# A change to a kernel

A Trainium2 kernel in raw Bass. Each change is traced through the code before it is run; then its result is given, and at the end why.

## The inputs

From the reference program:

~~~python
kernel_name = 'mk_seq_preln_d2_jaxref_r8_37e264'
~~~

The reference program's inputs, by name, type and shape:

~~~text
L0_attn_x: float32 [4, 1024, 128]
L0_attn_proj_w: float32 [2, 128, 512]
L0_attn_proj_b: float32 [2, 512]
L0_attn_reto_w: float32 [2, 128, 128]
L0_attn_reto_b: float32 [2, 128]
L0_attn_ln1_g: float32 [2, 128]
L0_attn_ln1_b: float32 [2, 128]
L0_attn_ln2_g: float32 [2, 128]
L0_attn_ln2_b: float32 [2, 128]
L0_attn_ffn1_w: float32 [2, 128, 512]
L0_attn_ffn1_b: float32 [2, 512]
L0_attn_ffn2_w: float32 [2, 512, 128]
L0_attn_ffn2_b: float32 [2, 128]
L0_attn_lnf_g: float32 [128]
L0_attn_lnf_b: float32 [128]
L0_ffn_centroids: float32 [8, 128]
L0_ffn_ln_g: float32 [128]
L0_ffn_ln_b: float32 [128]
L0_ffn_w1: float32 [8, 128, 512]
L0_ffn_b1: float32 [8, 512]
L0_ffn_w2: float32 [8, 512, 128]
L0_ffn_b2: float32 [8, 128]
L1_attn_wqk: float32 [128, 128]
L1_attn_bqk: float32 [128]
L1_attn_gamma: float32 [2, 128]
L1_attn_beta: float32 [2, 128]
L1_attn_wv: float32 [128, 128]
L1_attn_bv: float32 [128]
L1_attn_rel_bias: float32 [32]
L1_ffn_rw1: float32 [128, 512]
L1_ffn_rb1: float32 [512]
L1_ffn_rw2: float32 [512, 8]
L1_ffn_rb2: float32 [8]
L1_ffn_W1: float32 [8, 128, 512]
L1_ffn_b1: float32 [8, 512]
L1_ffn_W2: float32 [8, 512, 128]
L1_ffn_b2: float32 [8, 128]
~~~

## The kernel

This version passes the check below. Parts that the changes do not touch are left out, as marked.

~~~python
from contextlib import ExitStack
import numpy as np
import concourse.bass as bass
from concourse import mybir
F32 = mybir.dt.float32
I32 = mybir.dt.int32
U32 = mybir.dt.uint32
ALU = mybir.AluOpType
ACT = mybir.ActivationFunctionType
AX = mybir.AxisListType
P = 128
NB = 4
SEQ = 1024
TPS = SEQ // P
NT = NB * TPS
NG = NT // 4
TOK = NT * P
# ... lines 18 to 21 left out
CAP = TOK // NE
# ... lines 23 to 26 left out
BLOCKS = 2 * NT + NE
# ... lines 28 to 38 left out
def pack(inputs):
    columns = [np.asarray(inputs[name])[part].reshape(n, P).T for name, part, n in COLUMNS]
    rows = [np.asarray(inputs[name])[part].reshape(1, n) for name, part, n in REPEATED]
    return {"vectors": np.concatenate(columns, 1), "repeated": np.concatenate(rows, 1)}
def constants():
    head_gamma = 1.0 - 2.0 ** (-5.0 - np.arange(16, dtype=np.float64))
    g = np.repeat(head_gamma, 8)
    n = np.arange(SEQ, dtype=np.float64)
    p = np.arange(P)
    decay_q = g[:, None] ** n[None]
    decay_k = g[:, None] ** -n[None]
    slot = (p // 8) % 4
    m = p % SUB
    chunk = np.arange(SEQ // SUB)
    decay_rows = g[None, None, :] ** -(chunk[None, :, None] * SUB + m[:, None, None])
    decay_rows = decay_rows * (p[:, None, None] // SUB == slot[None, None, :])
    slot_rows = (p[:, None] // SUB == slot[None]).astype(np.float64)
    causal = (np.tile(np.arange(SUB), 4)[None] >= m[:, None]).astype(np.float64)
    slot_mask = (slot[:, None] == np.arange(4)[None]).astype(np.float64)
    quad_mask = (p[:, None] // 32 == np.arange(4)[None]).astype(np.float64)
    ident = np.eye(P)
    order = np.tile(8.0 - np.arange(8), (P, 1))
    small = np.concatenate([ident, causal, slot_rows, slot_mask, quad_mask, order], 1)
    d = np.maximum(np.arange(-P + 1, SEQ), 0)
    large = 16 + (np.log(np.maximum(d, 1) / 16) / np.log(8) * 16 + 1e-9).astype(int)
    bucket = np.where(d < 16, d, np.minimum(large, 31))
    onehot = (np.arange(32)[:, None] == bucket[None])
    onehot = np.concatenate([onehot, np.zeros((32, 1))], 1)
    dig, part = p // 8, p % 8
    steps = np.array([4096, 256, 16, 1])
    digit_hot = (dig[:, None] == np.arange(16)[None]).astype(np.float64)
    before = np.cumsum(steps) - steps
    thr = 1 + dig[:, None] * steps[None] - before[None]
    earlier = ((dig[:, None] == dig[None]) & (part[:, None] < part[None])).astype(np.float64)
# ... lines 73 to 80 stand in the diff
        "decay_rows": decay_rows.reshape(P, -1).astype(f), "small": small.astype(f),
        "onehot": onehot.astype(f), "search": search.astype(f), "dispatch": dispatch.astype(f),
    }
def after(n):
    return n + 1 + CREDIT
def mega_kernel(nc, w, out):
    with ExitStack() as ctx:
        def sb(name, shape, dt=F32):
            return ctx.enter_context(nc.sbuf_tensor(name, shape, dt))
        def sem(name):
            return ctx.enter_context(nc.semaphore(name))
        X = sb("X", [P, NT, P])
        R = sb("R", [P, NT, P])
        small = sb("small", [P, 400])
        ident, causal, slot_rows = small[:, 0:128], small[:, 128:256], small[:, 256:384]
        slot_mask, quad_mask = small[:, 384:388], small[:, 388:392]
        order = small[:, 392:400]
        ones_row = sb("ones_row", [1, P])
        zeros = sb("zeros", [P, P])
        vectors = sb("vectors", [P, sum(n for _, _, n in COLUMNS)])
        repeated = sb("repeated", [P, sum(n for _, _, n in REPEATED)])
        def packed(buf, table):
            views, c = [], 0
            for _, _, n in table:
                views.append(buf[:, c:c + n])
                c += n
            return views
        (proj_bc, ffn1_b, ln1_g, ln1_b, ln2_g, ln2_b, moe_b1, moe_g, moe_b, centroids, bqk, gamma, beta,
         rb1, top_b1) = packed(vectors, COLUMNS)
# ... lines 110 to 127 left out
        arena = sb("arena", [P, TOK])
        keys_hi = decay_rows[:].rearrange("p c f -> p (c f)").rearrange("p (e f) -> p e f", e=NE)
        keys_lo = arena[:].rearrange("p (e f) -> p e f", e=NE)
        search = sb("search", [P, 158])
        digit_hot, thr_const, earlier = search[:, 0:16], search[:, 16:20], search[:, 20:148]
        part_hot, own_code, own_base = search[:, 148:156], search[:, 156:157], search[:, 157:158]
        score = sb("score", [P, NE, NT])
        key = decay_q[:].bitcast(U32).rearrange("p (a n) -> p a n", a=4)
        key_f, key_t = [decay_k[:, 512 * j:512 * (j + 1)].rearrange("p (a n) -> p a n", a=4) for j in range(2)]
        cols = sb("cols", [P, 16])
        holds = sb("holds", [P, 16])
        failing = sb("failing", [P, 64])
        slots = sb("slots", [P, NT], U32)
        keys_d = nc.dram_tensor("keys_d", (2, NE, NT, P), F32).ap()
        routed_d = nc.dram_tensor("routed_d", (TOK, P), F32).ap()
        moe_d = nc.dram_tensor("moe_d", (TOK, P), F32).ap()
        wqk, wv = sb("wqk", [P, P]), sb("wv", [P, P])
        bv_row = sb("bv_row", [1, P])
        rel_bias = sb("rel_bias", [32, 1])
        rel_rows = sb("rel_rows", [32, P])
        toeplitz = sb("toeplitz", [P, SEQ])
        qT_all = moe_w1[:].rearrange("p e n -> p (e n)")
        kT_all = moe_w2[:].rearrange("p e f n -> p (e f n)")
        v_all = R
        bias_d = nc.dram_tensor("bias_d", (P, SEQ + P), F32).ap()
        rw1 = sb("rw1", [P, 512])
        rw2 = sb("rw2", [P, FF, NE])
        top_b2 = sb("top_b2", [NE, P])
        top_w1 = decay_rows[:].rearrange("p (e f) n -> p e (f n)", e=NE)
        top_w2 = arena[:].rearrange("p (e f n) -> p e f n", e=NE, f=FF)
        logits = score[:].rearrange("p a b -> p (a b)").rearrange("p (t e) -> p t e", e=NE)
        gates = sb("gates", [P, NT, NE])
# ... lines 160 to 170 stand in the diff
        rstd = sb("rstd", [P, 2, 4])
        mhalf, eps4 = sb("mhalf", [P, 4]), sb("eps4", [P, 4])
        xn = sb("xn", [P, 2, 512])
        xT = sb("xT", [P, 2, 512])
        x_rows = sb("x_rows", [P, 2, 4, 4, SUB])
        qs, ks = sb("qs", [P, P]), sb("ks", [P, P])
        q_quads = sb("q_quads", [P, 2, 4, 4, SUB])
        k_slots = sb("k_slots", [P, 2, 4, 4, SUB])
        gate_x = sb("gate_x", [P, 2, P])
        kv = sb("kv", [P, 2, 4, 256])
        probs = sb("probs", [P, 4, P])
        snap = sb("snap", [P, 4, P])
        ret = sb("ret", [P, 2, P])
        hid = sb("hid", [P, 2, FF, 512])
        routed = [b[:].rearrange("p u s g n -> p u (s g n)")[:, u, :] for b in (q_quads, k_slots) for u in range(2)]
        onehot = hid[0:32].rearrange("p u f n -> p (u f n)")[:, 0:SEQ + P]
        dist_bias = hid[:].rearrange("p u f n -> p (u f n)")[:, 2048:2048 + SEQ + P]
        rows512 = hid[:].rearrange("p u f n -> p (u f) n")
        hi_left, lo_left, free, code, chosen, scan, tie, scan_tie = [rows512[:, j, :] for j in range(8)]
        above, junk, zeros512 = xT[:, 0, :], xT[:, 1, :], xn[:, 0, :]
        COUNT = 4
        _, gelu_sb, recip_sb, w_sb = [rows512[:, 2 * j:2 * j + 2, :] for j in range(4)]
        z_sb = [rows512[:, 0, :], rows512[:, 1, :], xn[:, 0, :]]
        av_sb = xT
        w1_now, w2_now = [kT_all[:, 2048 * j:2048 * (j + 1)].rearrange("p (k n) -> p k n", k=4) for j in range(2)]
        block_x = x_rows[:, 0].rearrange("p s c n -> p s (c n)")
        block_y = x_rows[:, 1].rearrange("p s c n -> p s (c n)")
        block_xT = q_quads[:, 0, 0:2].rearrange("p s g n -> p s (g n)")
        b1_now = k_slots[:, 0, 0, 0, 0:16].rearrange("p (k f) -> p k f", k=4)
        bias_sums = qT_all
        second = decay_rows
        halves = [rows512[:, j, 256 * i:256 * (i + 1)] for j in (2, 3, 4) for i in range(2)]
        mask, second_hot, totals, running, slot_of, product = halves
        def by_tile(ap):
            return ap.rearrange("p (t e) -> p t e", e=NE)
        def by_expert(ap):
            return ap.rearrange("p (e t) -> p e t", e=NE)
        line = rows512[:, 5, :]
        starts, tokens_of, blocks_i, blocks_of, block_ends, shift_of = [line[:, 8 * i:8 * i + 8] for i in range(6)]
        slot_f, slot_row, slot_block, top_slots, row_i, block_i, top_gates = [line[:, 64 * i:64 * i + 64] for i in range(1, 8)]
        top_slots, row_i, block_i, blocks_i = [x.bitcast(U32) for x in (top_slots, row_i, block_i, blocks_i)]
        row_hot = rows512[:, 6, :].rearrange("p (k n) -> p k n", k=4)
        block_hot = rows512[:, 7, 0:4 * BLOCKS].rearrange("p (k n) -> p k n", k=4)
# ... lines 214 to 220 stand in the diff
        ps_xt = psum[0][:, 0:128]
        ps_y = psum[5][:, 0:128]
        ps_gate = psum[7][:, 0:128]
        ps_fm = psum[1]
        ps_kv = psum2[:, :].rearrange("p (s c) -> p s c", s=4)
        ps_sc = psum[4][:, :].rearrange("p (s c) -> p s c", s=4)
        ps_o = psum[5][:, :].rearrange("p (s g n) -> p s g n", s=4, g=4)
        ps_st = psum[6][:, 0:128]
        ps_t4 = psum[0]
        ps_h = [psum[1], psum[4], psum[5], psum[6]]
        ps_y4 = psum[7]
        ps_sim = [psum[1], psum[4], psum[5]]
        ps_av = [psum[6], psum[7]]
        ps_rank, ps_total, ps_token = psum[1][:, 0:256], psum[1][:, 256:512], psum[4][:, 0:BLOCKS]
        ps_bx, ps_bh, ps_by = psum[0][:, 0:P], [psum[1], psum[4]], [psum[5][:, 0:P], psum[6][:, 0:P]]
        ps_gT, ps_gb = psum2[0:NE, 0:512], psum2[:, 512:1024]
        def YT(h, u):
            return R[:].rearrange("p (g t) d -> p g (t d)", t=4)[:, 2 * h + u, :]
        names = {}
        def counter(name, engine):
            s = sem(name)
            names.setdefault(engine, []).append(s)
            return s
        loaded = {phase: sem(f"loaded_{phase}") for phase in ("x0", "x", "bias", "retention", "decays", "ffn", "moe", "rest")}
        passed = sem("passed")
        stored = sem("stored")
        const_ok = sem("const_ok")
        ln_stats = counter("ln_stats", "dve")
        ln_moments = counter("ln_moments", "dve")
# ... lines 250 to 342 left out
        hot_ok = counter("hot_ok", "dve")
        hot_used = counter("hot_used", "pe")
        tokens_ok = sem("tokens_ok")
        block_in = [sem(f"block_in{k}") for k in range(4)]
        block_t = counter("block_t", "pe")
# ... lines 348 to 352 left out
        block_y_sb = counter("block_y_sb", "dve")
        block_out = [sem(f"block_out{k}") for k in range(4)]
        back = [sem(f"back{g}") for g in range(NG)]
# ... lines 356 to 359 left out
        DIAG = [i for i, x in enumerate(UNITS) if x[3] == P * x[2]]
        ENDS = [i for i, x in enumerate(UNITS) if x[2] == 4 * x[1] + 3]
# ... lines 362 to 367 left out
        def ln_begin(dve, tiles, k, u):
            for j, t in enumerate(tiles):
# ... lines 370 to 381 left out
        def ln_end(dve, tiles, outs, k, u):
            dve.wait_ge(ln_rstd, after(k))
            for j, (t, o) in enumerate(zip(tiles, outs)):
                last = nc.vector.tensor_scalar(o, t, mv[:, u, j, 0:1], rstd[:, u, j:j + 1],
                                               ALU.subtract, ALU.mult)
# ... lines 387 to 400 left out
        def _(sp):
            def load(phase, dst, src):
                sp.dma_start(dst, src, allow_slow_non_contiguous=True).then_inc(loaded[phase], 16)
# ... lines 404 to 429 left out
            load("rest", dispatch[:], w["dispatch"])
            sp.wait_ge(bias_ok, 3)
            sp.dma_start(bias_d, dist_bias).then_inc(bias_out, 16)
            sp.wait_ge(bias_out, 16)
            sp.dma_start(toeplitz[:], bass.AP(bias_d.tensor, P - 1, [[SEQ + P - 1, P], [1, SEQ]])).then_inc(bias_in, 16)
            sp.wait_ge(key_ok, 3)
            sp.dma_start(keys_d.rearrange("h (a e) t n -> (e t) (h a) n", a=2), key_t).then_inc(key_out, 16)
            sp.wait_ge(key_out, 16)
            for e in range(NE - 1):
                for h, keys in enumerate((keys_hi, keys_lo)):
                    src = keys_d[h, e].rearrange("(q t) n -> q (t n)", q=8).unsqueeze(0).to_broadcast([16, 8, 512])
                    sp.dma_start(keys[:, e, :], src).then_inc(key_in[e], 16)
            sp.wait_ge(slots_ok, 2)
            sp.dma_start(top_w1, w["L1_ffn_W1"].rearrange("e k n -> k e n")).then_inc(late, 16)
            sp.dma_start(top_w2, w["L1_ffn_W2"].rearrange("e (f k) n -> k e f n", k=P)).then_inc(late, 16)
            sp.wait_ge(scattered, 16 * NT)
            def rows_of(t, e):
                return t[CAP * e:CAP * (e + 1), :].rearrange("(t p) d -> p t d", p=P)
            for e in range(NE + 3):
                if e < NE:
                    if e >= 4:
                        sp.wait_ge(moe_stored[e % 4], 16 * (e // 4))
                    sp.dma_start(routed[e % 4].rearrange("p (t d) -> p t d", t=4),
                                 rows_of(routed_d, e)).then_inc(routed_in[e % 4], 16)
                d = e - 3
                if d >= 0:
                    sp.wait_ge(moe_out, d + 1)
                    sp.dma_start(rows_of(moe_d, d),
                                 routed[d % 4].rearrange("p (t d) -> p t d", t=4)).then_inc(moe_stored[d % 4], 16)
            for g in range(NG):
# ... lines 460 to 470 stand in the diff
                             X[:, 4 * g:4 * g + 4, :]).then_inc(stored, 16)
            sp.wait_ge(stored, 16 * NG)
        @block.tensor
        def _(pe):
            for s in names["pe"]:
                pe.sem_inc(s, CREDIT)
            pe.wait_ge(const_ok, 4)
            inputs_in(pe, "bias")
            pe.wait_ge(rel_ok, 1)
            for j, (c0, n) in enumerate(((0, 512), (512, 512), (1024, P))):
                m = nc.tensor.matmul(psum[(0, 1, 4)[j]][0:P, 0:n], rel_rows[:], onehot[:, c0:c0 + n], start=True, stop=True)
            m.then_inc(bias_ps, 1)
            pe.wait_ge(bias_ok, 3)
            inputs_in(pe, "retention")
            def transpose_tile(T, u, lnk):
                pe.wait_ge(ln_out, after(lnk))
                pe.wait_ge(xt_sb, after(T - 1))
                nc.tensor.transpose(ps_xt, xn[:, u, 0:P], ident).then_inc(xt_ps, 1)
            def project(T, u, l):
                pe.wait_ge(xt_sb, after(T))
                pe.wait_ge(qk_sb, after(T - 1))
                x = x_rows[:, u, :, 0, :]
                for c in range(2):
                    last = nc.tensor.matmul(ps_fm[:, c * P:(c + 1) * P], proj_w[:, l, c * P:(c + 1) * P], x,
                                            start=True, stop=True)
                last.then_inc(fm_ps, 1)
                pe.wait_ge(gate_sb, after(T - 1))
                nc.tensor.matmul(ps_gate, proj_w[:, l, 3 * P:4 * P], x, start=True, stop=True).then_inc(gate_ps, 1)
            def project_kv(T, u, l):
# ... lines 500 to 577 left out
            for l in range(LAYERS):
# ... lines 579 to 585 left out
                with pe.Fori(1, NB - 1) as b:
# ... lines 587 to 596 left out
                with pe.Fori(0, NG // 2 - 1) as h:
# ... lines 598 to 610 left out
            with pe.Fori(0, NG // 2) as h:
# ... lines 612 to 618 left out
            with pe.Fori(0, NE - 1) as e:
# ... lines 620 to 679 left out
            with pe.Fori(0, NG // 2 - 1) as h:
# ... lines 681 to 744 left out
            with pe.Fori(0, NG // 2 - 1) as h:
# ... lines 746 to 750 left out
            nc.tensor.matmul(ps_rank, before_in_tile, mask, start=True, stop=True)
            nc.tensor.matmul(ps_total, all_ones, mask, start=True, stop=True).then_inc(rank_ps, 1)
            pe.wait_ge(gates_ok, 1)
            for g in range(NG):
# ... lines 755 to 759 left out
                for i in range(NE * g, NE * (g + 1)):
                    pe.wait_ge(hot_ok, after(i))
                    nc.tensor.matmul(ps_token, row_hot[:, i % 4, :], block_hot[:, i % 4, :], start=i == 0,
# ... lines 763 to 769 left out
            def block_transpose(h, k):
# ... lines 771 to 773 left out
                nc.tensor.transpose(ps_bx, block_x[:, k, :], ident).then_inc(block_t, 1)
# ... lines 775 to 783 left out
            def block_result(h, k):
                b, u = 4 * h + k, k % 2
                pe.wait_ge(block_h_sb, after(b))
                pe.wait_ge(block_y_sb, after(b - 2))
                for f in range(FF):
                    m = nc.tensor.matmul(ps_by[u], rows512[:, u, P * f:P * (f + 1)], w2_now[:, k, P * f:P * (f + 1)],
# ... lines 790 to 801 left out
            with pe.Fori(0, BLOCKS // 4 - 1) as h:
                four_blocks(h)
            four_blocks(BLOCKS // 4 - 1, last=True)
        @block.scalar
        def _(act):
# ... lines 807 to 809 left out
            def copy_xt(T, u, l):
                act.wait_ge(xt_ps, after(T))
                act.wait_ge(kv_ps, after(T - 2))
                src = ps_xt.rearrange("p (s m) -> p s m", s=4).unsqueeze(2).to_broadcast([P, 4, 4, SUB])
# ... lines 814 to 845 left out
            for l in range(LAYERS):
# ... lines 847 to 850 left out
                with act.Fori(0, NB - 1) as b:
# ... lines 852 to 859 left out
                with act.Fori(0, NG // 2 - 1) as h:
# ... lines 861 to 864 left out
            with act.Fori(0, NG // 2) as h:
# ... lines 866 to 887 left out
            def silus(h, u, left=NG):
# ... lines 889 to 892 left out
                nc.scalar.activation(rows512[:, u, :], ps_h[2 * u][:, :], ACT.Silu, bias=bqk[:, 0:1]).then_inc(z_ready, 1)
# ... lines 894 to 896 left out
            with act.Fori(0, NG // 2 - 1) as h:
# ... lines 898 to 932 left out
            copy_top(0, 0)
            with act.Fori(0, NG // 2 - 1) as h:
                for u in range(2):
                    router_relu(h, u)
            for u in range(2):
                router_relu(NG // 2 - 1, u, left=2 - u)
            act.wait_ge(shift_ok, 1)
            nc.scalar.activation(route[:, 3].rearrange("p t e -> p (t e)"), route[:, 2].rearrange("p t e -> p (t e)"),
                                 ACT.Exp).then_inc(exp_ok, 1)
            for g in range(NG):
                u = g % 2
                act.wait_ge(gate_t, after(g))
                act.wait_ge(gate_b, after(g - 2))
                nc.scalar.activation(gatesT[:, u, :], ps_gT, ACT.Copy).then_inc(gate_T, 1)
                act.wait_ge(gate_b, after(g))
                nc.scalar.activation(bias_sums[:, 512 * g:512 * (g + 1)], ps_gb, ACT.Copy).then_inc(gate_kept, 1)
            def block_copy(h, k):
                act.wait_ge(block_t, after(4 * h + k))
                nc.scalar.activation(block_xT[:, k % 2, :], ps_bx, ACT.Copy).then_inc(block_T, 1)
            def block_relu(h, k):
                b, u = 4 * h + k, k % 2
                act.wait_ge(block_h_ps, after(b))
                act.wait_ge(block_y_ps, after(b - 2))
                for f in range(FF):
                    a = nc.scalar.activation(rows512[:, u, P * f:P * (f + 1)], ps_bh[u][:, P * f:P * (f + 1)], ACT.Relu,
                                             bias=b1_now[:, k, f:f + 1])
                a.then_inc(block_h_sb, 1)
            block_copy(0, 0)
            block_relu(0, 0)
# ... lines 962 to 973 stand in the diff
                dve.sem_inc(s, CREDIT)
            nc.vector.memset(ones_row[:], 1.0).then_inc(const_ok, 1)
            nc.vector.memset(zeros[:], 0.0).then_inc(const_ok, 1)
            inputs_in(dve, "bias")
            dve.wait_ge(const_ok, 4)
            nc.vector.tensor_scalar(rel_rows[:], zeros[0:32, :], rel_bias[:, 0:1], None, ALU.add).then_inc(rel_ok, 1)
            def first_norm(begin, h, u):
                xs = [X[:, 4 * (2 * h + u) + j, :] for j in range(4)]
                rs = [R[:, 4 * (2 * h + u) + j, :] for j in range(4)]
                if begin:
                    ln_begin(dve, xs, 2 * h + u, u)
                else:
                    ln_end(dve, xs, rs, 2 * h + u, u)
            inputs_in(dve, "x0")
            first_norm(True, 0, 0)
            first_norm(True, 0, 1)
            inputs_in(dve, "x")
            with dve.Fori(0, NG // 2 - 1) as h:
                for u in range(2):
                    first_norm(False, h, u)
                    first_norm(True, h + 1, u)
            for u in range(2):
                first_norm(False, NG // 2 - 1, u)
            dve.wait_ge(bias_ps, 1)
            for j, (c0, n) in enumerate(((0, 512), (512, 512), (1024, P))):
                nc.vector.tensor_scalar(dist_bias[:, c0:c0 + n], psum[(0, 1, 4)[j]][:, 0:n], float(P ** 0.5 / STD),
                                        float(0.75 - MU / STD), ALU.mult, ALU.add).then_inc(bias_ok, 1)
            dve.wait_ge(ln_out, after(NG - 1))
            inputs_in(dve, "retention")
            def norm_begin(t, T, u, l, k):
                ln_begin(dve, [R[:, t, :]], k, u)
            def norm_end(t, T, u, l, k):
                dve.wait_ge(xt_ps, after(T - 2))
                ln_end(dve, [R[:, t, :]], [xn[:, u, 0:P]], k, u)
            def read_products(T, i, u, l):
# ... lines 1009 to 1011 left out
                nc.vector.scalar_tensor_tensor(qs[:], ps_fm[:, 0:P], proj_bc[:, l, 0:1],
                                               decay_q[:, n0:n0 + P], ALU.add, ALU.mult)
                nc.vector.scalar_tensor_tensor(ks[:], ps_fm[:, P:2 * P], proj_bc[:, l, 1:2],
                                               decay_k[:, n0:n0 + P], ALU.add, ALU.mult).then_inc(qk_sb, 1)
                dve.wait_ge(kv_ps, after(T))
                dve.wait_ge(o_ps, after(T - 2))
                nc.vector.tensor_tensor(kv[:, u], ps_kv, kv_bias[:, l, :].unsqueeze(1).to_broadcast([P, 4, 256]),
                                        ALU.add).then_inc(kv_biased, 1)
            def make_probs(T):
                dve.wait_ge(scores_ps, after(T))
                dve.wait_ge(o_ps, after(T - 1))
                nc.vector.tensor_tensor(probs[:], ps_sc, causal.unsqueeze(1).to_broadcast([P, 4, P]),
                                        ALU.mult).then_inc(probs_sb, 1)
            def gate_out(T, u):
# ... lines 1026 to 1028 left out
                for g in range(4):
                    q = slice(32 * g, 32 * g + 32)
                    last = nc.vector.tensor_tensor(
                        ret[q, u, :].rearrange("p (s n) -> p s n", s=4), ps_o[q, :, g, :],
                        gate_x[q, u, :].rearrange("p (s n) -> p s n", s=4), ALU.mult)
                last.then_inc(ret_sb, 1)
            def add_residual(t, T):
                dve.wait_ge(y_ps, after(T))
                nc.vector.tensor_tensor(R[:, t, :], R[:, t, :], ps_y, ALU.add).then_inc(res_done, 1)
# ... lines 1038 to 1051 left out
            def tiles_of(h, u):
                return [R[:, 8 * h + (4 * u + j), :] for j in range(4)]
# ... lines 1054 to 1060 left out
            def ffn_add(h, u, l):
                G = 2 * h + (l * NG + u)
                dve.wait_ge(y4_ps, after(G))
                r = R[:, :, :].rearrange("p (g t) d -> p g (t d)", t=4)[:, 2 * h + u, :]
                nc.vector.tensor_tensor(r, r, ps_y4[:, :], ALU.add).then_inc(y4_done, 1)
            for l in range(LAYERS):
# ... lines 1067 to 1074 left out
                with dve.Fori(1, NB - 1) as b:
# ... lines 1076 to 1084 left out
                with dve.Fori(0, NG // 2 - 1) as h:
# ... lines 1086 to 1107 left out
            with dve.Fori(0, NG // 2 - 1) as h:
# ... lines 1109 to 1123 left out
            with dve.Fori(0, NG // 2 - 1) as h:
# ... lines 1125 to 1144 left out
            with dve.Fori(0, NG // 2 - 1) as h:
# ... lines 1146 to 1153 left out
            def step(ins):
                n_steps[0] += 1
                ins.then_inc(step_ok, 1)
                dve.wait_ge(step_ok, n_steps[0])
# ... lines 1158 to 1161 left out
            step(nc.vector.tensor_tensor(key[:, 1, :], bits.bitcast(U32), key[:, 0, :], ALU.bitwise_xor))
            step(nc.vector.tensor_scalar(key[:, 2, :], key[:, 1, :], 16, None, ALU.logical_shift_right))
            step(nc.vector.tensor_scalar(key[:, 3, :], key[:, 1, :], 65535, None, ALU.bitwise_and))
# ... lines 1165 to 1178 left out
            def assign(e):
# ... lines 1180 to 1184 left out
                def step(ins):
                    begin(ins)
                    dve.wait_ge(step_ok, STEPS * e + (start + m[0]))
# ... lines 1188 to 1195 left out
                def search_key(row, need, first):
                    for it in range(4):
# ... lines 1198 to 1203 left out
                        else:
                            held = 16.0 ** (4 - it)
                            if it == 1:
                                grow = lambda: nc.vector.tensor_scalar(digits, col(3), held, None, ALU.mult)
                            else:
                                grow = lambda: nc.vector.scalar_tensor_tensor(digits, col(3), held, other, ALU.mult, ALU.add)
# ... lines 1210 to 1217 left out
                        begin(nc.vector.scalar_tensor_tensor(col(6 if it == 3 else 2), col(3), size, add, ALU.mult, ALU.add))
                        step(nc.vector.scalar_tensor_tensor(failing[:, 16 * it:16 * it + 16], holds[:], 0.5, ps_fm[:, 0:16],
                                                            ALU.is_lt, ALU.mult))
                    step(nc.vector.tensor_reduce(col(9), failing[:], AX.X, ALU.max))
                step(nc.vector.tensor_tensor(hi_left, keys_hi[:, e, :], free, ALU.mult))
                search_key(hi_left, float(CAP), lambda: nc.vector.tensor_tensor(code, code, free, ALU.add))
                begin(nc.vector.tensor_scalar(col(7), col(9), -1.0, float(CAP), ALU.mult, ALU.add))
                begin(nc.vector.scalar_tensor_tensor(lo_left, hi_left, col(6), keys_lo[:, e, :], ALU.is_equal, ALU.mult))
                step(nc.vector.tensor_scalar(chosen, hi_left, col(6), None, ALU.is_gt))
                search_key(lo_left, col(7), lambda: nc.vector.tensor_tensor(free, free, chosen, ALU.subtract))
                step(nc.vector.tensor_scalar(tie, lo_left, col(6), None, ALU.is_equal))
# ... lines 1229 to 1233 left out
                step(nc.vector.scalar_tensor_tensor(tie, scan_tie, col(8), tie, ALU.is_le, ALU.mult))
# ... lines 1235 to 1239 left out
            with dve.Fori(0, NE - 1) as e:
# ... lines 1241 to 1243 left out
            step(nc.vector.tensor_scalar(chosen, code, own_code, None, ALU.is_equal))
# ... lines 1245 to 1247 left out
            nc.vector.scalar_tensor_tensor(chosen, scan, col(8), chosen, ALU.add, ALU.mult).then_inc(slots_ok, 1)
# ... lines 1249 to 1266 left out
            nc.vector.tensor_tensor(X[:].rearrange(flat), X[:].rearrange(flat), R[:].rearrange(flat),
# ... lines 1268 to 1273 left out
            def make_qk(h, u):
                dve.wait_ge(z_ready, after(2 * h + u))
                for j, dst in enumerate((qT_all, kT_all)):
                    last = nc.vector.tensor_scalar(dst.rearrange("p (g n) -> p g n", n=512)[:, 2 * h + u, :],
                                                   rows512[:, u, :], gamma[:, j:j + 1], beta[:, j:j + 1],
                                                   ALU.mult, ALU.add)
# ... lines 1280 to 1282 left out
            with dve.Fori(0, NG // 2 - 1) as h:
# ... lines 1284 to 1296 left out
            def make_z(i):
# ... lines 1298 to 1303 left out
                nc.vector.scalar_tensor_tensor(z, ps_sim[i % 3][:, 0:n], float(1 / (SEQ * STD)), toeplitz[:, x0:x0 + n],
                                               ALU.mult, ALU.add).then_inc(z1_sb, 1)
# ... lines 1306 to 1335 left out
            def keep_logits(h, u):
                dve.wait_ge(logit_ps, after(2 * h + u))
                nc.vector.tensor_tensor(logits.rearrange("p (g t) e -> p g t e", t=4)[:, 2 * h + u],
                                        ps_y4[:, 0:4 * NE].rearrange("p (t e) -> p t e", e=NE),
                                        rb2[:].unsqueeze(1).to_broadcast([P, 4, NE]), ALU.add).then_inc(logit_sb, 1)
            for u in range(2):
                top_norm(0, u, first=True)
            with dve.Fori(0, NG // 2 - 1) as h:
# ... lines 1344 to 1349 left out
            def over(ap):
                return ap.unsqueeze(2).to_broadcast([P, NT, NE])
            def first_of(values, top, out):
                step(nc.vector.tensor_tensor(out, values, over(top), ALU.is_equal))
                step(nc.vector.tensor_tensor(out, out, order.unsqueeze(1).to_broadcast([P, NT, NE]), ALU.mult))
                step(nc.vector.tensor_reduce(peak[:, 3, :], out, AX.X, ALU.max))
                step(nc.vector.tensor_tensor(out, out, over(peak[:, 3, :]), ALU.is_equal))
# ... lines 1357 to 1359 left out
            step(nc.vector.scalar_tensor_tensor(
                route[:, 1].rearrange("p t e -> p (t e)"), route[:, 0].rearrange("p t e -> p (t e)"), -3e38,
                logits.rearrange("p t e -> p (t e)"), ALU.mult, ALU.add))
# ... lines 1363 to 1367 left out
            step(nc.vector.tensor_tensor(gates[:], by_tile(mask), route[:, 3], ALU.mult))
            step(nc.vector.tensor_reduce(peak[:, 2, :], gates[:], AX.X, ALU.add))
            step(nc.vector.reciprocal(peak[:, 1, :], peak[:, 2, :]))
            step(nc.vector.tensor_tensor(gates[:], gates[:], over(peak[:, 1, :]), ALU.mult))
# ... lines 1372 to 1381 left out
            begin(nc.vector.tensor_tensor(slot_of, running, totals, ALU.subtract))
            step(nc.vector.tensor_copy(starts[:, 1:NE], last_tile[:, 0:NE - 1]))
            step(nc.vector.tensor_tensor(tokens_of, last_tile, starts, ALU.subtract))
            step(nc.vector.tensor_scalar(blocks_i, tokens_of, float(P - 1), None, ALU.add))
            step(nc.vector.tensor_scalar(blocks_i, blocks_i, 7, None, ALU.logical_shift_right))
            step(nc.vector.tensor_copy(blocks_of, blocks_i))
            step(nc.vector.tensor_tensor_scan(block_ends, blocks_of, product[:, 0:NE], 0.0, ALU.add, ALU.add))
            step(nc.vector.tensor_tensor(shift_of, block_ends, blocks_of, ALU.subtract))
            step(nc.vector.scalar_tensor_tensor(shift_of, shift_of, float(P), starts, ALU.mult, ALU.subtract))
            step(nc.vector.tensor_tensor(by_expert(slot_of), by_expert(slot_of),
                                         shift_of.unsqueeze(2).to_broadcast([P, NE, NT]), ALU.add))
            step(nc.vector.tensor_tensor(by_expert(slot_of), by_expert(slot_of),
                                         by_tile(ps_rank).rearrange("p t e -> p e t"), ALU.add))
            for c, hot in enumerate((route[:, 0], by_tile(second_hot))):
                for values, sums in ((by_expert(slot_of).rearrange("p e t -> p t e"), slot_f), (gates[:], top_gates)):
                    step(nc.vector.tensor_tensor(by_tile(product), hot, values, ALU.mult))
                    step(nc.vector.tensor_reduce(sums[:, NT * c:NT * (c + 1)], by_tile(product), AX.X, ALU.add))
            step(nc.vector.tensor_copy(top_slots, slot_f))
            begin(nc.vector.tensor_scalar(row_i, top_slots, P - 1, None, ALU.bitwise_and))
            step(nc.vector.tensor_scalar(block_i, top_slots, 7, None, ALU.logical_shift_right))
            begin(nc.vector.tensor_copy(slot_row, row_i))
            step(nc.vector.tensor_copy(slot_block, block_i))
            step(nc.vector.tensor_tensor(ended, block_ends.unsqueeze(1).to_broadcast([P, BLOCKS, NE]),
                                         iota[:, 0:BLOCKS].unsqueeze(2).to_broadcast([P, BLOCKS, NE]), ALU.is_le))
            step(nc.vector.tensor_reduce(expert_f, ended, AX.X, ALU.add))
            step(nc.vector.tensor_scalar(expert_of, expert_f, float(NE - 1), None, ALU.min))
            with dve.Fori(0, 2 * NT // 4) as h:
                for k in range(4):
                    i = 4 * h + k
# ... lines 1411 to 1419 stand in the diff
                b = 4 * h + k
                e = dve.value_load(expert_of.unsqueeze(2)[0:1, b, :], min_val=0, max_val=NE - 1)
                dve.wait_ge(block_y_ps, after(b - 4))
                nc.vector.tensor_copy(w1_now[:, k, :], top_w1[:, e, :])
                nc.vector.tensor_copy(w2_now[:, k, :], arena[:].rearrange("p (e n) -> p e n", e=NE)[:, e, :])
                nc.vector.tensor_copy(b1_now[:, k, :], top_b1[:, e, :]).then_inc(weights_now, 1)
            def four_results(h, first=False, last=False):
                for k in range(4):
                    dve.wait_ge(block_y_ps, after(4 * h + k))
                    if not first:
                        dve.wait_ge(block_out[k], 16 * h)
                    nc.vector.tensor_copy(block_y[:, k, :], ps_by[k % 2]).then_inc(block_y_sb, 1)
                    if not last:
                        stage_weights(h + 1, k)
            for k in range(4):
                stage_weights(0, k)
            four_results(0, first=True)
            with dve.Fori(1, BLOCKS // 4 - 1) as h:
                four_results(h)
            four_results(BLOCKS // 4 - 1, last=True)
            for g in range(NG):
# ... lines 1441 to 1447 stand in the diff
                        last = nc.vector.scalar_tensor_tensor(X[:, t, :], results[:, t, :], top_gates[:, NT * c + t:NT * c + t + 1],
                                                              X[:, t, :], ALU.mult, ALU.add)
                    step(last)
                dve.sem_inc(top_added, 1)
        @block.gpsimd
        def _(pool):
            for s in names["pool"]:
                pool.sem_inc(s, CREDIT)
            nc.gpsimd.memset(mhalf[:], -0.5).then_inc(const_ok, 1)
            nc.gpsimd.memset(eps4[:], EPS).then_inc(const_ok, 1)
            pool.wait_ge(const_ok, 4)
            with pool.Fori(0, NG // 2) as h:
                for u in range(2):
                    ln_root(pool, 4, 2 * h + u, u)
            def spread(T, u):
                pool.wait_ge(qk_sb, after(T))
                pool.wait_ge(o_ps, after(T - 2))
                for src, mask, dst in ((qs, quad_mask, q_quads), (ks, slot_mask, k_slots)):
                    last = nc.gpsimd.tensor_tensor(
                        dst[:, u], src[:, :].rearrange("p (s n) -> p s n", s=4).unsqueeze(2).to_broadcast([P, 4, 4, SUB]),
                        mask.unsqueeze(1).unsqueeze(3).to_broadcast([P, 4, 4, SUB]), ALU.mult)
                last.then_inc(qk_spread, 1)
            def decay_kv(T, i, u):
                pool.wait_ge(kv_biased, after(T))
                c0 = 4 * (i % TPS)
                nc.gpsimd.tensor_tensor(kv[:, u, :, 0:P], kv[:, u, :, 0:P], decay_rows[:, c0:c0 + 4, :], ALU.mult)
                nc.gpsimd.tensor_tensor(kv[:, u, :, P:2 * P], kv[:, u, :, P:2 * P],
                                        slot_rows.unsqueeze(1).to_broadcast([P, 4, P]), ALU.mult).then_inc(kv_ready, 1)
            def retention_tile(b, i, l, left=8):
# ... lines 1477 to 1483 left out
            def ffn_bias(h, u, l):
                G = 2 * h + (l * NG + u)
                pool.wait_ge(y4_done, after(G))
                r = R[:, :, :].rearrange("p (g t) d -> p g t d", t=4)[:, 2 * h + u, :, :]
                nc.gpsimd.tensor_tensor(r, r, ffn2_b[:, l, :].unsqueeze(1).to_broadcast([P, 4, P]),
                                        ALU.add).then_inc(bias_done, 1)
            inputs_in(pool, "retention", "decays")
            for l in range(LAYERS):
# ... lines 1492 to 1495 left out
                with pool.Fori(0, NB - 1) as b:
# ... lines 1497 to 1502 left out
                with pool.Fori(0, NG // 2 - 1) as h:
# ... lines 1504 to 1508 left out
            def final_scale(h, u):
# ... lines 1510 to 1512 left out
                nc.gpsimd.tensor_tensor(y, y, lnf_g[:, :].unsqueeze(1).to_broadcast([P, 4, P]), ALU.mult).then_inc(fin_g, 1)
                pool.wait_ge(fin_g, after(g))
                nc.gpsimd.tensor_tensor(y, y, lnf_b[:, :].unsqueeze(1).to_broadcast([P, 4, P]), ALU.add).then_inc(fin_b, 1)
            for u in range(2):
                ln_root(pool, 4, LN_FIN + u, u)
            with pool.Fori(0, NG // 2 - 1) as h:
# ... lines 1519 to 1523 left out
            with pool.Fori(0, NG) as h:
# ... lines 1525 to 1527 left out
            for t in range(NT):
                nc.gpsimd.indirect_dma_start(
                    out=routed_d, out_offset=bass.IndirectOffsetOnAxis(ap=slots[:, t:t + 1], axis=0),
                    in_=R[:, t, :], in_offset=None).then_inc(scattered, 16)
            for e in range(2):
                ln_root(pool, 4, LN_MOE + e, e)
            for e in range(NE):
                if e + 2 < NE:
                    ln_root(pool, 4, LN_MOE + e + 2, e % 2)
                pool.wait_ge(moe_y_sb, e + 1)
                r = routed[e % 4].rearrange("p (t d) -> p t d", t=4)
                nc.gpsimd.tensor_tensor(r, r, moe_b2[:, e, :].unsqueeze(1).to_broadcast([P, 4, P]),
                                        ALU.add).then_inc(moe_out, 1)
            for u in range(4):
                pool.wait_ge(moe_stored[u], 16 * NE // 4)
            for t in range(NT):
                nc.gpsimd.indirect_dma_start(
                    out=R[:, t, :], out_offset=None, in_=moe_d,
                    in_offset=bass.IndirectOffsetOnAxis(ap=slots[:, t:t + 1], axis=0)).then_inc(gathered, 16)
            with pool.Fori(0, NG // 2) as h:
                for u in range(2):
                    ln_root(pool, 4, 2 * h + (LN_ATT + u), u)
            for i in range(NU):
                n = UNITS[i][4]
                pool.wait_ge(gelu_ok, i + 1)
                pool.wait_ge(recip_ok, i + 1)
                if i >= 2:
                    pool.wait_ge(pv_done, i - 1)
                nc.gpsimd.tensor_tensor(w_sb[:, i % 2, 0:n], gelu_sb[:, i % 2, 0:n], recip_sb[:, i % 2, 0:n],
                                        ALU.mult).then_inc(w_ok, 1)
                if i in DIAG:
                    pool.wait_ge(w_ok, i + 1)
                    nc.gpsimd.affine_select(out=w_sb[:, i % 2, 0:P], in_=w_sb[:, i % 2, 0:P], compare_op=ALU.is_ge,
                                            fill=0.0, base=0, pattern=[[1, P]], channel_multiplier=-1).then_inc(masked, 1)
            with pool.Fori(0, NG // 2) as h:
                for u in range(2):
                    ln_root(pool, 4, 2 * h + (LN_TOP + u), u)
# ... lines 1565 to 1585 stand in the diff
    from concourse import mybir as _mybir
    from concourse.bass_utils import run_bass_kernel_spmd as _run
    nc = _bacc.Bacc("TRN2", target_bir_lowering=False, num_devices=1)
    arrays, aps = {}, {}
    for name, a in list(inputs.items()) + list(pack(inputs).items()) + list(constants().items()):
        a = _np.ascontiguousarray(a)
        arrays[f"in_{name}_dram"] = a
        aps[name] = nc.dram_tensor(f"in_{name}_dram", a.shape, _mybir.dt.from_np(a.dtype), kind="ExternalInput").ap()
    out = nc.dram_tensor("out_0_dram", (NB, SEQ, P), F32, kind="ExternalOutput").ap()
    mega_kernel(nc, aps, out)
    r = _run(nc, [arrays], core_ids=[0])
    return r.results[0]["out_0_dram"]
~~~

## The check

Each version is built for the chip and then run in the instruction-level simulator with its race detector on. The run must end, and the outputs must be finite and agree with the reference within bounds. A version can fail by a data race, a semaphore race, a deadlock, NaN or inf, wrong values, a read of memory that it has not written, or a refusal by the build. The simulator fills memory that was never written with NaN and refuses most reads of bytes that still belong to an earlier tile.

## Change 1, to the kernel above

~~~diff
--- before.py
+++ after.py
@@ -73,8 +73,9 @@
     part_hot = (part[:, None] == np.arange(8)[None]).astype(np.float64)
     own = np.stack([dig + 1.0, CAP * dig - 1.0], 1)
     search = np.concatenate([digit_hot, thr, earlier, part_hot, own], 1)
-    tokens = np.tile(P * np.arange(NT)[None] + p[:, None], (1, 2))
-    dispatch = np.concatenate([p[:, None] < p[None], np.ones((P, P)), np.tile(p, (P, 1)), tokens], 1)
+    choices = 1 + P * np.arange(2 * NT)[None] + p[:, None]
+    dispatch = np.concatenate([p[:, None] < p[None], np.ones((P, P)), np.tile(p, (P, 1)), choices,
+                               1 + 2 * TOK + P * np.arange(BLOCKS)[None] + p[:, None]], 1)
     f = np.float32
     return {
         "decay_q": decay_q.astype(f), "decay_k": decay_k.astype(f),
@@ -160,11 +161,11 @@
         route = sb("route", [P, 4, NT, NE])
         peak = sb("peak", [P, 4, NT])
         gatesT = sb("gatesT", [NE, 2, 512])
-        dispatch = sb("dispatch", [P, 3 * P + 2 * NT])
-        before_in_tile, all_ones, iota, token_id = (dispatch[:, 0:P], dispatch[:, P:2 * P], dispatch[:, 2 * P:3 * P],
-                                                    dispatch[:, 3 * P:])
+        dispatch = sb("dispatch", [P, 3 * P + 2 * NT + BLOCKS])
+        before_in_tile, all_ones, iota = [dispatch[:, P * j:P * (j + 1)] for j in range(3)]
+        choice_id, empty_id = dispatch[:, 3 * P:3 * P + 2 * NT], dispatch[:, 3 * P + 2 * NT:]
         y_d = nc.dram_tensor("y_d", (TOK, P), F32).ap()
-        top_d = nc.dram_tensor("top_d", (BLOCKS * P, P), F32).ap()
+        top_d = nc.dram_tensor("top_d", (2 * TOK + BLOCKS * P, P), F32).ap()
         stats = sb("stats", [P, 2, 4, 6])
         mv = sb("mv", [P, 2, 4, 2])
         veps = sb("veps", [P, 2, 4])
@@ -214,7 +215,8 @@
         ended = rows512[:, 6:8, :].rearrange("p u n -> p (u n)")[:, 0:NE * BLOCKS].rearrange("p (b e) -> p b e", e=NE)
         expert_f = rows512[:, 7, 288:288 + BLOCKS]
         expert_of = rows512[:, 7, 360:360 + BLOCKS].bitcast(I32)
-        token_of = rows512[:, 7, 432:432 + BLOCKS].bitcast(U32)
+        choice_f, is_empty = [halves[j][:, 0:BLOCKS] for j in range(2)]
+        choice_of, token_of = [halves[j][:, 128:128 + BLOCKS].bitcast(U32) for j in range(2)]
         psum = [ctx.enter_context(nc.psum_tensor(f"ps{i}", [P, 512], F32)) for i in range(2)]
         psum2 = ctx.enter_context(nc.psum_tensor("psb", [P, 1024], F32))
         psum += [None, None] + [ctx.enter_context(nc.psum_tensor(f"ps{i}", [P, 512], F32)) for i in range(4, 8)]
@@ -460,11 +462,12 @@
                 sp.wait_ge(ln_out, after(LN_TOP + g))
                 sp.dma_start(y_d.rearrange("(g t p) d -> p g t d", g=NG, p=P)[:, g],
                              xn[:, g % 2, :].rearrange("p (t d) -> p t d", t=4)).then_inc(y_out[g % 2], 16)
-            with sp.Fori(0, BLOCKS // 4) as h:
-                for k in range(4):
-                    sp.wait_ge(block_y_sb, after(4 * h + k))
-                    sp.dma_start(top_d.rearrange("(b p) d -> p b d", p=P)[:, 4 * h + k, :],
-                                 block_y[:, k, :]).then_inc(block_out[k], 16)
+            for k in range(4):
+                sp.wait_ge(block_out[k], 16 * BLOCKS // 4)
+            for g in range(NG):
+                for c, results in enumerate((R, second)):
+                    sp.dma_start(results[:, 4 * g:4 * g + 4, :],
+                                 top_d[0:2 * TOK].rearrange("(c g t p) d -> p c g t d", c=2, g=NG, p=P)[:, c, g]).then_inc(back[g], 16)
             for g in range(NG):
                 sp.wait_ge(top_added, g + 1)
                 sp.dma_start(out.rearrange("b (t p) d -> p (b t) d", p=P)[:, 4 * g:4 * g + 4, :],
@@ -962,12 +965,12 @@
             block_copy(0, 1)
             with act.Fori(0, BLOCKS // 4 - 1) as h:
                 for k in range(4):
+                    block_copy(h + (k + 2) // 4, (k + 2) % 4)
                     block_relu(h + (k + 1) // 4, (k + 1) % 4)
-                    block_copy(h + (k + 2) // 4, (k + 2) % 4)
             for k in range(3):
-                block_relu(BLOCKS // 4 - 1, k + 1)
                 if k < 2:
                     block_copy(BLOCKS // 4 - 1, k + 2)
+                block_relu(BLOCKS // 4 - 1, k + 1)
         @block.vector
         def _(dve):
             for s in names["dve"]:
@@ -1411,9 +1414,14 @@
                     dve.wait_ge(hot_used, after(i - 4))
                     nc.vector.tensor_scalar(row_hot[:, k, :], iota, slot_row.unsqueeze(2)[:, i, :], None, ALU.is_equal)
                     nc.vector.tensor_scalar(block_hot[:, k, :], iota[:, 0:BLOCKS], slot_block.unsqueeze(2)[:, i, :],
-                                            token_id.unsqueeze(2)[:, i, :], ALU.is_equal, ALU.mult).then_inc(hot_ok, 1)
+                                            choice_id.unsqueeze(2)[:, i, :], ALU.is_equal, ALU.mult).then_inc(hot_ok, 1)
             dve.wait_ge(hot_used, after(2 * NT - 1))
-            nc.vector.tensor_copy(token_of, ps_token).then_inc(tokens_ok, 1)
+            step(nc.vector.tensor_copy(choice_f, ps_token))
+            step(nc.vector.tensor_scalar(is_empty, choice_f, 0.0, None, ALU.is_equal))
+            step(nc.vector.tensor_tensor(is_empty, is_empty, empty_id, ALU.mult))
+            step(nc.vector.tensor_tensor(choice_f, choice_f, is_empty, ALU.add))
+            step(nc.vector.tensor_scalar(choice_of, choice_f, -1.0, None, ALU.add))
+            nc.vector.tensor_scalar(token_of, choice_of, TOK - 1, None, ALU.bitwise_and).then_inc(tokens_ok, 1)
             dve.wait_ge(late, 32)
             dve.wait_ge(tokens_ok, 1)
             def stage_weights(h, k):
@@ -1441,7 +1449,7 @@
                 dve.wait_ge(gate_kept, after(g))
                 step(nc.vector.tensor_tensor(X_groups[:, g, :], X_groups[:, g, :], bias_sums[:, 512 * g:512 * (g + 1)],
                                              ALU.add))
-                dve.wait_ge(back[g], 16 * 8)
+                dve.wait_ge(back[g], 16 * 2)
                 for c, results in enumerate((R, second)):
                     for j in range(4):
                         t = 4 * g + j
@@ -1565,21 +1573,20 @@
             pool.wait_ge(tokens_ok, 1)
             for u in range(2):
                 pool.wait_ge(y_out[u], 16 * NG // 2)
-            for b in range(BLOCKS):
-                if b >= 4:
-                    pool.wait_ge(block_t, after(b - 4))
+            def gather_block(b):
                 nc.gpsimd.indirect_dma_start(
                     out=block_x[:, b % 4, :], out_offset=None, in_=y_d,
                     in_offset=bass.IndirectOffsetOnAxis(ap=token_of[:, b:b + 1], axis=0)).then_inc(block_in[b % 4], 16)
-            for k in range(4):
-                pool.wait_ge(block_out[k], 16 * BLOCKS // 4)
-            for g in range(NG):
-                for c, results in enumerate((R, second)):
-                    for t in range(4 * g, 4 * g + 4):
-                        nc.gpsimd.indirect_dma_start(
-                            out=results[:, t, :], out_offset=None, in_=top_d,
-                            in_offset=bass.IndirectOffsetOnAxis(ap=top_slots[:, NT * c + t:NT * c + t + 1], axis=0)
-                        ).then_inc(back[g], 16)
+            for b in range(4):
+                gather_block(b)
+            for b in range(BLOCKS):
+                if b + 4 < BLOCKS:
+                    pool.wait_ge(block_t, after(b))
+                    gather_block(b + 4)
+                pool.wait_ge(block_y_sb, after(b))
+                nc.gpsimd.indirect_dma_start(
+                    out=top_d, out_offset=bass.IndirectOffsetOnAxis(ap=choice_of[:, b:b + 1], axis=0),
+                    in_=block_y[:, b % 4, :], in_offset=None).then_inc(block_out[b % 4], 16)
 def kernel(**inputs):
     import numpy as _np
     import concourse.bacc as _bacc
~~~

### Trace

1. Hunks in order.
 - `constants`: `tokens` becomes `choices` (64 columns), and 72 columns for empty slots are appended.
 - `dispatch` tile: 448 to 520 columns. `token_id` gives way to `choice_id` and `empty_id`. `top_d` grows from BLOCKS*P rows to 2*TOK + BLOCKS*P.
 - `token_of` moves from rows512 row 7 to `halves[1]`. `choice_f`, `is_empty` and `choice_of` appear in `halves[0]` and `halves[1]`.
 - sync: the `top_d` stores go; waits on `block_out` and 16 loads into `R` and `second` with `back[g]` come.
 - scalar: `block_copy` and `block_relu` swap places.
 - vector: `choice_id` scalar, six index operations, `back` wait 128 to 32.
 - gpsimd: gathers interleave with scatters into `top_d`; the final gathers go.

2. Sizes. NT = 32, TOK = 4096, NG = 8. `halves` are 256 wide and viewed as (t e), so NE = 8 and BLOCKS = 72. The dispatch array has 128+128+128+64+72 = 520 columns, and the tile has 384+64+72 = 520. Growth is 288 bytes per partition.

3. Index arithmetic. Column i = c*32 + t of `choices` at partition p is 1 + 128i + p, running 1..8192. Minus 1 this is c*4096 + 128t + p; `bitwise_and` with 4095 yields token 128t + p. An empty slot sums to 0, so `is_empty` is 1 and `empty_id` adds 8193 + 128b + p; the destination is 8192 + 128b + p, at most 8192 + 9215 = 17407. `top_d` has 8192 + 9216 = 17408 rows. Destinations are unique, which the Trainium skill demands within one scatter. The empty slot's token is (128b + p) mod 4096, a row of `y_d` that exists. All values are exact in fp32, below 2^24.

4. Are the new operands legal? `tensor_scalar(choice_of, choice_f, -1.0, ...)` writes integers from fp32, as `blocks_i` does. The AND reads and writes U32, as `row_i` does. Only the first operation has a PSUM operand, `ps_token`, and its output is SBUF. No rule is broken.

5. Do the new bytes collide? `choice_f` is row 2, columns 0:72; `choice_of` is row 2, 128:200; `is_empty` and `token_of` are row 2 at 256:328 and 384:456. These were `mask` and `second_hot`. `second_hot` was last read in the `for c, hot` loop, each read inside `step`. `mask` went into `ps_rank` and `ps_total`; the vector engine consumes their results in building `slot_of`, though the wait on `rank_ps` lies in left-out lines. During blocks, `block_relu` writes only rows 0 and 1; `top_gates` is in row 5 and `expert_of` in row 7. The indices survive.

6. Chain of six operations. `dve.wait_ge(hot_used, after(2 * NT - 1))` orders the read of `ps_token`. Five operations end in `step`, which waits on `step_ok`; the sixth carries `tokens_ok`. So gpsimd, after `tokens_ok`, sees both `token_of` and `choice_of`. Could the first hidden product of odd blocks overwrite psum[4] early? It needs transposed block data, hence a gather, hence `tokens_ok`. Closed.

7. gpsimd loop. Gathers 0..3 are issued first. At b = 0: wait `block_t` for 0, gather 4 into `block_x` slot 0, wait `block_y_sb` for 0, scatter 0 from `block_y` slot 0. At b = 30: gather 34 into slot 2 after transpose 30. At b = 67: gather 71. At b = 68..71 only scatters. Each slot reuse has the same transpose condition as the old b-4 wait.

8. Can holding back gathers starve TensorE? Gather n is issued in trip n-4, after scatter n-5, which needs result n-5. Transpose n would have to run more than four blocks ahead of results to close a cycle. `block_result` waits for `block_y_sb` of b-2, and the scalar order has copies at most two ahead; a transposed block five ahead would find `ps_bx` still waiting for a copy. The vector engine's copy b waits for `block_out` of b-4, whose scatter is already issued in trip b-4. No cycle from these lines.

9. `block_y` reuse: four_results(h) waits `block_out[k]` at 16*h, h = 0 exempt. Slot k has exactly h scatters before, one in flight at a time, because the next needs the next copy. Final total 18*16 = 288 = `16 * BLOCKS // 4`. No intermediate count can be met by another DMA.

10. Scalar swap: does copy b+2 overwrite `block_xT[:, b % 2]` while hidden product b still reads it? Sequence: copy 0, relu 0, copy 1, copy 2, relu 1, copy 3, relu 2. Copy b+2 follows relu b, which did `act.wait_ge(block_h_ps, after(b))`. That is the needed product; the formerly earlier relu b+1 was stronger than required. At the end: h = 16, k = 3 gives copy 69, relu 68; then copy 70, relu 69, copy 71, relu 70, relu 71. Complete.

11. Does the swap deadlock? Copy b+2 now precedes relu b+1, so transpose b+2 may not follow result b+1 on TensorE. The TensorE order in `four_blocks` is left out. Transposing b+2 next to hidden b+1, or after result b, both work, since result b needs only relu b. Only an order with no lookahead would stick, and `last=True` with a trip count of one less points to lookahead. This stays a residual risk.

12. Final loads on sync. All four `block_out` totals are awaited, so every scatter has landed. The view `(c g t p)` has 2*8*4*128 = 8192 rows; [:, c, g] gives [P, 4, 128], matching `results[:, 4*g:4*g+4, :]`. Row c*4096 + 128t + p reaches partition p, tile t. Each of the 8192 rows was written by one choice, so nothing unwritten is read. `back[g]` gets 2*16 = 32 and the wait is 32.

13. `second` is `decay_rows`, aliased by `top_w1`. Its last reads are in `stage_weights`, before the last `block_y_sb` on the same vector queue; that increment leads through scatter and `block_out` to sync. `R` was formerly overwritten behind the same four waits, and gpsimd's `tokens_ok` and `y_out` waits precede every scatter, so they carry over. The removed sync waits on `block_y_sb` reappear on gpsimd.

14. Scatters 0..71 to `top_d` are mutually unordered, but they hit distinct rows, as the `routed_d` scatters do. Weighing: no certain fault. The riskiest access is the early `block_copy` into `block_xT`, closed by `act.wait_ge(block_h_ps, after(b))` in the previous relu; the unseen TensorE order leaves a small deadlock chance. The forecast is a pass.

Verdict before the run: it passes the check (chance of passing: 84 in 100).

### Result

The version passed the check.

## Why change 1 passed

A near version failed with a data race:

~~~text
RaceCondition: Single-core race (core 0)
WRITE(top_d) without proper synchronization with prior op WRITE(top_d) that updates block_out1 to 240, but this WRITE only waited on block_out1 >= 224. Both are SDMA packets (numbered per (queue, engine) ring, over the whole run, in the order their producers registered them): prior is packet #183 on SWDGE queue 0 (qPoolDynamic) engine 8; current is packet #185 on SWDGE queue 0 (qPoolDynamic) engine 8: same ring (engine 8), but no packet from #183 up to (not including) #185 carries DMB or WB, and a bit on the later packet itself orders nothing before it. Remedy: DMB or WB on the earlier packet  [cut]
[cut]
~~~

From that version to this one:

~~~diff
--- before.py
+++ after.py
@@ -76,5 +76,5 @@
     choices = 1 + P * np.arange(2 * NT)[None] + p[:, None]
     dispatch = np.concatenate([p[:, None] < p[None], np.ones((P, P)), np.tile(p, (P, 1)), choices,
-                               1 + 2 * TOK + p[:, None]], 1)
+                               1 + 2 * TOK + P * np.arange(BLOCKS)[None] + p[:, None]], 1)
     f = np.float32
     return {
@@ -162,9 +162,9 @@
         peak = sb("peak", [P, 4, NT])
         gatesT = sb("gatesT", [NE, 2, 512])
-        dispatch = sb("dispatch", [P, 3 * P + 2 * NT + 1])
+        dispatch = sb("dispatch", [P, 3 * P + 2 * NT + BLOCKS])
         before_in_tile, all_ones, iota = [dispatch[:, P * j:P * (j + 1)] for j in range(3)]
         choice_id, empty_id = dispatch[:, 3 * P:3 * P + 2 * NT], dispatch[:, 3 * P + 2 * NT:]
         y_d = nc.dram_tensor("y_d", (TOK, P), F32).ap()
-        top_d = nc.dram_tensor("top_d", (2 * TOK + P, P), F32).ap()
+        top_d = nc.dram_tensor("top_d", (2 * TOK + BLOCKS * P, P), F32).ap()
         stats = sb("stats", [P, 2, 4, 6])
         mv = sb("mv", [P, 2, 4, 2])
@@ -1419,5 +1419,6 @@
             step(nc.vector.tensor_copy(choice_f, ps_token))
             step(nc.vector.tensor_scalar(is_empty, choice_f, 0.0, None, ALU.is_equal))
-            step(nc.vector.scalar_tensor_tensor(choice_f, is_empty, empty_id, choice_f, ALU.mult, ALU.add))
+            step(nc.vector.tensor_tensor(is_empty, is_empty, empty_id, ALU.mult))
+            step(nc.vector.tensor_tensor(choice_f, choice_f, is_empty, ALU.add))
             step(nc.vector.tensor_scalar(choice_of, choice_f, -1.0, None, ALU.add))
             nc.vector.tensor_scalar(token_of, choice_of, TOK - 1, None, ALU.bitwise_and).then_inc(tokens_ok, 1)
~~~

The weak place is the scatter of empty slots. A slot that no choice filled still sends its row to `top_d`, and scatters of neighbouring blocks are issued without waiting for each other's completion; only a block four back is awaited, through `dve.wait_ge(block_out[k], 16 * h)`. Disjoint destinations must therefore keep the rest apart.

`1 + 2 * TOK + P * np.arange(BLOCKS)[None] + p[:, None]` gives every block its own 128 spare rows: block b, partition p goes to 8192 + 128b + p, at most 17407 of 17408 rows.

The near version used `1 + 2 * TOK + p[:, None]`, so every block's empty slot at partition p hit row 8192 + p. Its message fits: a prior write raising `block_out1` to 240 is the fifteenth scatter of slot 1, block 57, and the current write only had 224, the fourteenth. The current write is likely block 58, whose chain passes the wait for 16*14 made by copy 57; the message does not name it. The column per block also rules out the one operation with a per-partition scalar; here two `tensor_tensor` operations take its place.

The rule comes from the message and from the Trainium skill's DMA page: DMAs on one queue are not ordered by the queue, and the ordering that a kernel author has is the completion semaphore. Rows from 8192 on are never read back; what the collision would do on a chip was not run.

The trace in hindsight. Step 14 decided it, naming "distinct rows", with step 3's formula 8192 + 128b + p behind it. Step 3 found the destinations unique but cited the rule for one scatter only, so step 14 had to carry it across scatters.

Step 14 is false in "Scatters 0..71 to `top_d` are mutually unordered": scatter b+4 needs `block_y_sb` of b+4, and that copy waits for `block_out[k]` at 16*h, so it follows completion of scatter b, as step 9 had found. Scatters four or more blocks apart do not overlap.

Step 11 rested on left-out TensorE lines and guessed lookahead from `last=True`; step 8 leaned partly on unseen waits. The pass settles both doubts for the simulator. Step 5 left the `rank_ps` wait unseen.

To carry over. When a change turns stores into indirect scatters with several in flight, check that destinations differ across all scatters that may overlap, filler rows for empty slots included, not only within each scatter.
